# A change to a kernel

A Trainium2 kernel in Tile for eight cores. Each change is traced through the code before it is run; then its result is given, and at the end why.

## The inputs

From the reference program:

~~~python
kernel_name = 'mk_adaln_d1_jaxref_r8_ee359a'
~~~

The reference program's inputs, by name, type and shape, before any split over the cores:

~~~text
L0_attn_x: bfloat16 [4, 256, 512]
L0_attn_Wq: bfloat16 [512, 512]
L0_attn_Wk: bfloat16 [512, 128]
L0_attn_Wv: bfloat16 [512, 128]
L0_attn_Wo: bfloat16 [512, 512]
L0_ffn_w12: bfloat16 [1024, 512]
L0_ffn_b12: bfloat16 [1024]
L0_ffn_w3: bfloat16 [512, 512]
L0_ffn_b3: bfloat16 [512]
L0_c: bfloat16 [4, 512]
L0_wmod: bfloat16 [512, 3072]
~~~

## The kernel

This version passes the check below.

~~~python
import numpy as np
import ml_dtypes
import concourse.bass as bass
from concourse import mybir
from concourse.libnrt import (
    TRN2_NUM_CORES_PER_NODE,
    PhysicalAddress,
    get_dma_mask_from_physical,
    logical_to_physical_core_id,
)
A = mybir.ActivationFunctionType
O = mybir.AluOpType
BF = mybir.dt.bfloat16
F32 = mybir.dt.float32
CORES = ("core_a", "core_b", "hbm")
GROUPS = [list(range(8))]
def input_shard_spec():
    return {
        "L0_attn_x": (("core_a", "core_b"), None, None),
        "L0_ffn_w12": (CORES, None),
        "L0_ffn_w3": (CORES, None),
        "L0_wmod": (None, CORES),
    }
def _consts():
    inv = 1.0 / 10000.0 ** (np.arange(0, 16, 2) / 16.0)
    rot = np.zeros((128, 128), np.float32)
    for j in range(4):
        b = 32 * j
        for r in range(8):
            for a, c in ((r, r), (r + 24, r), (r + 8, r + 8), (r + 16, r + 8),
                         (r + 8, r + 16), (r + 16, r + 16), (r, r + 24), (r + 24, r + 24)):
                rot[b + a, b + c] = 1.0
    perm = np.zeros((2, 128, 256), np.float32)
    rest = np.zeros((2, 128, 256 + 128 + 128), np.float32)
    for h in range(2):
        order = [np.arange(64) + 64 * blk for blk in (h, 1 - h, 3 - h, 2 + h)]
        t0 = np.concatenate(order[:2])
        t1 = np.concatenate(order[2:])
        tok = np.concatenate([t0, t1])
        ang = tok[None, :] * inv[:, None]
        cos, sin = np.cos(ang), np.sin(ang)
        rest[h, :, 0:256] = np.tile(np.concatenate([cos, cos, sin, -sin], 0), (4, 1))
        for k, t in enumerate((t0, t1)):
            perm[h, t - 128 * k, 128 * k + np.arange(128)] = 1.0
            rest[h, :, 256 + 64 * k:320 + 64 * k] = t[:, None] <= t[None, :64]
        rest[h, :, 384:512] = rot
    return perm.astype(ml_dtypes.bfloat16), rest.astype(ml_dtypes.bfloat16)
def kernel(tc, ins, outs):
    E = mybir.EngineType
    with (
        tc.sbuf_pool(name="sb", bufs=1) as sb,
        tc.psum_pool(name="ps", bufs=1) as ps,
        tc.manual_schedule(engines={E.PE, E.Activation, E.DVE, E.Pool, E.SP}),
    ):
        _body(tc, ins, outs, sb, ps)
def _body(tc, ins, outs, sb, ps):
    nc = tc.nc
    E = mybir.EngineType
    pe, dve, act, pool, sp = nc.tensor, nc.vector, nc.scalar, nc.gpsimd, nc.sync
    ins = {k: v[tuple(slice(None) for _ in v.shape)] for k, v in ins.items()}
    x, out = ins["L0_attn_x"], outs[0][:, :, :]
    cperm, crest = _consts()
    cperm = nc.inline_tensor(cperm, name="adaln_perm")
    crest = nc.inline_tensor(crest, name="adaln_rest")
    def T(name, shape, dt=BF, **kw):
        return sb.tile(shape, dt, name=name, **kw)
    def S(name, dt=F32):
        return ps.tile([128, 2, 512 if dt is F32 else 1024], dt, tag="S", bufs=2, name=name)
    def OB(name, shape, dt=F32):
        return ps.tile(list(shape), dt, tag="o", bufs=2, name=name)
    def TB(name, shape, dt=F32):
        return ps.tile(list(shape), dt, tag="t", bufs=2, name=name)
    ones = T("ones", [128, 512])
    onef = T("onef", [128, 1], F32)
    eps = T("eps", [128, 1], F32)
    vz = T("vz", [128, 2, 8, 48])
    oz = T("oz", [128, 48])
    every = [T(f"every{b}", [128, 7, 512]) for b in range(1)]
    ident = T("ident", [128, 128])
    sel = T("sel", [8, 8, 128])
    c16 = T("c16", [16, 128])
    wm = T("wm", [128, 4, 384])
    xt = [T(f"x{k}", [128, 512]) for k in range(2)]
    pmt = T("pmt", [128, 256])
    cst = T("cst", [128, 512])
    wk = T("wk", [128, 4, 128])
    wv = T("wv", [128, 4, 128])
    wq = [T(f"wq{s}", [128, 4, 256]) for s in range(2)]
    wo = T("wo", [128, 4, 512])
    w12s = T("w12s", [128, 512])
    w3s = T("w3s", [64, 512])
    b12 = T("b12", [1, 1024])
    b3 = T("b3", [1, 512])
    kp = "(c p) f -> p c f"
    wmd = ins["L0_wmod"].rearrange(kp, p=128)
    wqd = ins["L0_attn_Wq"].rearrange(kp, p=128)
    sp.dma_start(out=c16[:], in_=ins["L0_c"].rearrange("b (c p) -> (b c) p", p=128))
    sp.dma_start(out=xt[0][:], in_=x[0, 0:128, :])
    sp.dma_start(out=xt[1][:], in_=x[0, 128:256, :])
    sp.dma_start(out=wm[:, 0:2], in_=wmd[:, 0:2])
    sp.dma_start(out=wm[:, 2:4], in_=wmd[:, 2:4])
    sp.dma_start(out=wk[:], in_=ins["L0_attn_Wk"].rearrange(kp, p=128))
    sp.dma_start(out=wq[0][:], in_=wqd[:, :, 0:256])
    act.preload_act_table_set("exp_and_others")
    pid = act.partition_id()
    h01 = pid % 2
    act.dma_start(out=pmt[:], in_=cperm[bass.ds(h01, 1), :, :].rearrange("o p f -> (o p) f"))
    rope = cst[:, 0:256]
    mask = [cst[:, 256:320], cst[:, 320:384]]
    rotP = cst[:, 384:512]
    perm = [pmt[:, 0:128], pmt[:, 128:256]]
    dve.memset(ones[:], 1.0)
    pool.affine_select(out=ident[:], in_=ones[:, 0:128], pattern=[[-1, 128]], compare_op=O.is_equal,
                       fill=0.0, base=0, channel_multiplier=1)
    pool.memset(eps[:], 1e-5)
    pool.memset(onef[:], 1.0)
    pool.memset(vz[:], 0.0)
    pool.memset(oz[:], 0.0)
    pool.memset(oz[:, 16:32], 1.0)
    pool.tensor_copy(sel[:], ident[0:8, 0:8].unsqueeze(2).to_broadcast([8, 8, 128]))
    early = S("early")
    def warm(n, cols=512):
        for _ in range(n):
            pe.matmul(early[:, 0, 0:cols], ones[:, 0:128], ones[:, 0:cols], start=True, stop=True)
    warm(4)
    th = T("th", [16, 128], F32)
    sc16 = T("sc16", [16, 128])
    sct = T("sct", [128, 4, 4])
    act.activation(th[:], c16[:], A.Tanh, scale=0.5)
    act.preload_act_table_set("natural_log_exp_and_others")
    dve.scalar_tensor_tensor(sc16[:], th[:], 1.0, c16[:], op0=O.add, op1=O.mult)
    pct = TB("pct", (128, 16), BF)
    pe.transpose(pct[:], sc16[:], ident[0:16, 0:16])
    mv = [T(f"mv{k}", [128, 2], F32) for k in range(3)]
    rs = [T(f"rs{k}", [128, 1], F32) for k in range(3)]
    hn = [T(f"hn{k}", [128, 512]) for k in range(2)]
    def stats(k, srcs):
        st = T(f"st{k}", [128, len(srcs), 6], F32)
        for i, src in enumerate(srcs):
            dve.bn_stats(st[:, i, :], src)
        dve.bn_aggr(mv[k][:], st[:].rearrange("p n s -> p (n s)"))
    def rstd(k):
        act.activation(rs[k][:], mv[k][:, 1:2], A.Ln, bias=eps[:, 0:1])
        act.activation(rs[k][:], rs[k][:], A.Exp, scale=-0.5)
    def norm_x(k):
        dve.tensor_scalar(hn[k][:], xt[k][:], mv[k][:, 0:1], rs[k][:, 0:1], op0=O.subtract, op1=O.mult)
    stats(0, [xt[0][:]])
    dve.tensor_copy(sct[:], pct[:].rearrange("p (b c) -> p c b", b=4))
    rstd(0)
    stats(1, [xt[1][:]])
    norm_x(0)
    warm(3)
    pm = TB("pm", (128, 3, 4))
    def pm_mm(k):
        for j in range(3):
            pe.matmul(pm[:, j, :], wm[:, k, 128 * j:128 * (j + 1)], sct[:, k, :], start=k == 0 and j == 0, stop=k == 3,
                      skip_group_check=True)
    pm_mm(0)
    pm_mm(1)
    warm(1)
    pm_mm(2)
    pm_mm(3)
    act.activation(rs[1][:], mv[1][:, 1:2], A.Ln, bias=eps[:, 0:1])
    msend = T("msend", [128, 8, 3], F32)
    for h in range(2):
        act.activation(msend[:].rearrange("p (b h) j -> p b h j", h=2)[:, :, h, :],
                       pm[:].rearrange("p j b -> p b j"), A.Copy, scale=0.5)
    act.activation(rs[1][:], rs[1][:], A.Exp, scale=-0.5)
    norm_x(1)
    act.copy(wq[1][0:1, 0, 0:1], msend[0:1, 0, 0:1])
    act.dma_start(out=cst[:], in_=crest[bass.ds(h01, 1), :, :].rearrange("o p f -> (o p) f"))
    sp.dma_start(out=wq[1][:], in_=wqd[:, :, 256:512])
    sp.dma_start(out=wv[:], in_=ins["L0_attn_Wv"].rearrange(kp, p=128))
    sp.dma_start(out=w12s[:], in_=ins["L0_ffn_w12"])
    sp.dma_start(out=w3s[:], in_=ins["L0_ffn_w3"])
    wod = ins["L0_attn_Wo"].rearrange("(s a i d) f -> s i a d f", s=2, a=8, i=2, d=16)
    for s in range(2):
        for i in range(2):
            sp.dma_start(out=wo[:, 2 * s + i, :], in_=wod[s, i])
    sp.dma_start(out=b12[:], in_=ins["L0_ffn_b12"].unsqueeze(0))
    sp.dma_start(out=b3[:], in_=ins["L0_ffn_b3"].unsqueeze(0))
    modr = T("modr", [128, 8, 3], F32)
    with tc.collective(replica_groups=GROUPS, shared_outs=[modr[:]], sems=1) as cc:
        (recv,) = cc.sems
        inc = cc.remote_dma_broadcast_einops(modr[:], msend[:], remote_sem=recv, rearrange="R p S f -> S p R f")
        cc.wait_inc(recv, inc, acquire=[modr[:]])
    mod = modr[:].rearrange("p r j -> p (r j)")
    sa, ca, ga, sb_, cb, gb = (mod[:, 4 * i:4 * i + 4] for i in range(6))
    wk2 = T("wk2", [128, 4, 8, 2, 16])
    wq2 = T("wq2", [128, 4, 2, 4, 4, 2, 16])
    wk5 = wk[:].rearrange("p c (g d) -> p c g d", g=8)
    wq6 = [w[:].rearrange("p c (j i d) -> p c i j d", j=4, i=4) for w in wq]
    wkd = wk2[:].rearrange("p c (s j) a d -> p c s (j a d)", s=2)
    wqd_ = wq2[:].rearrange("p c s i j a d -> p c s i (j a d)")
    def dupq(eng, c, s):
        eng.tensor_copy(wq2[:, c, s], wq6[s][:, c].unsqueeze(3).to_broadcast([128, 4, 4, 2, 16]))
    phT = [OB("phT", (128, 2, 256), BF) for _ in range(2)]
    phf = [phT[f // 2][:, f % 2, :] for f in range(4)]
    for k in range(2):
        for f in range(4):
            pe.transpose(phf[f][:, 128 * k:128 * (k + 1)], hn[k][:, 128 * f:128 * (f + 1)], perm[k])
        warm(1, 256)
    warm(1, 256)
    ca1 = T("ca1", [128, 4], F32)
    hT = T("hT", [128, 4, 256])
    dve.tensor_scalar(ca1[:], ca, 1.0, None, op0=O.add)
    cb1 = T("cb1", [128, 4], F32)
    sg = T("sg", [128, 2, 4], F32)
    ab = T("ab", [128, 2, 4], F32)
    gc = T("gc", [128, 8])
    gT = T("gT", [8, 128])
    gbc = []
    gab = mod.rearrange("p (k f) -> p k f", f=4)[:, 2:6:3, :]
    def mod_h(eng, f):
        if eng is act:
            act.activation(hT[:, f, :], phf[f], A.Identity, scale=ca1[:, f:f + 1], bias=sa[:, f:f + 1])
        else:
            dve.tensor_scalar(hT[:, f, :], phf[f], ca1[:, f:f + 1], sa[:, f:f + 1], op0=O.mult, op1=O.add)
    def gate_rows(n):
        pg = TB("pg", (128, 512))
        for f in range(4):
            pe.matmul(pg[:, 128 * f:128 * (f + 1)], sel[:, 4 * n + f, :], gT[:], start=True, stop=True)
        g = T(f"gbc{n}", [128, 512])
        act.copy(g[:], pg[:])
        gbc.append(g)
    mod_h(dve, 0)
    mod_h(act, 2)
    mod_h(dve, 1)
    mod_h(act, 3)
    dve.tensor_copy(wk2[:], wk5.unsqueeze(3).to_broadcast([128, 4, 8, 2, 16]))
    dve.tensor_scalar(sg[:], gab, 0.0, 0.5, op0=O.is_ge, op1=O.subtract)
    dve.tensor_tensor(ab[:], gab, sg[:], op=O.mult)
    dve.scalar_tensor_tensor(gc[:].rearrange("p (k f) -> p k f", k=2), ab[:], 0.125, sg[:], op0=O.max, op1=O.mult)
    pgt = TB("pgt", (8, 128), BF)
    pe.transpose(pgt[:], gc[:], ident[:])
    dve.tensor_scalar(gT[:], pgt[:], 4.0, None, op0=O.mult)
    gate_rows(0)
    gate_rows(1)
    dupq(pool, 1, 0)
    dupq(pool, 3, 0)
    pool.tensor_scalar(cb1[:], cb, 1.0, None, op0=O.add)
    dupq(dve, 0, 0)
    dupq(dve, 2, 0)
    kcs = T("kcs", [128, 2, 256])
    krT = T("krT", [128, 2, 256])
    qT = [T(f"qT{s}", [128, 4, 128]) for s in range(2)]
    qown = hT[:].rearrange("p c (k t) -> p c k t", k=2)[:, :, :, 0:64]
    rq = rope.rearrange("p (k t) -> p k t", k=2)[:, :, 0:64].unsqueeze(1).to_broadcast([128, 2, 2, 64])
    pk = [None, None]
    pq = [[None, None], [None, None]]
    forder = (0, 2, 1, 3)
    zorder = (0, 1, 2, 3)
    def k_mm(s):
        pk[s] = OB("pk", (128, 256))
        for n, c in enumerate(forder):
            pe.matmul(pk[s][:], wkd[:, c, s], hT[:, c, :], start=n == 0, stop=n == 3)
    def k_rope(s):
        dve.tensor_tensor(kcs[:, s, :], pk[s][:], rope, op=O.mult)
    def k_rot(s):
        pr = OB("pr", (128, 256))
        pe.matmul(pr[:], rotP, kcs[:, s, :], start=True, stop=True)
        if s:
            dve.tensor_copy(krT[:, s, :], pr[:])
        else:
            act.copy(krT[:, s, :], pr[:])
    def q_mm(s, b, ap):
        for i in range(2):
            for n, c in enumerate(forder):
                pe.matmul(ap[:, 128 * i:128 * i + 128].rearrange("p (k t) -> p k t", k=2), wqd_[:, c, s, 2 * b + i],
                          qown[:, c], start=n == 0, stop=n == 3)
        pq[s][b] = ap
    def q_rope(s, b):
        dve.tensor_tensor(qT[s][:, 2 * b:2 * b + 2, :].rearrange("p i (k t) -> p i k t", k=2),
                          pq[s][b].rearrange("p (i k t) -> p i k t", i=2, k=2), rq, op=O.mult)
    k_mm(0)
    k_rope(0)
    pqa = S("pqa")
    q_mm(0, 0, pqa[:, 0, 0:256])
    q_rope(0, 0)
    q_mm(0, 1, early[:, 1, 0:256])
    q_rope(0, 1)
    k_rot(0)
    k_mm(1)
    k_rope(1)
    et = {}
    oT = T("oT", [128, 2, 256])
    oL = [None, None]
    lnl = T("lnl", [128, 2, 256], F32)
    def scores0(u):
        s, j0 = divmod(2 * u, 4)
        t0 = S("t0")
        for d in range(2):
            j = j0 + d
            r = slice(32 * j, 32 * j + 32)
            pe.matmul(t0[:, d, :], krT[r, s, 0:128], qT[s][r], start=True, stop=True, tile_position=(32 * j, 0))
        e0 = T("e0", [128, 8, 128], bufs=4)
        act.activation(e0[:].rearrange("p (d i) t -> p d (i t)", d=2), t0[:], A.Exp, scale=0.25)
        et[u] = [e0]
    def scores1(u):
        s, j0 = divmod(2 * u, 4)
        t1 = [TB("t1", (128, 256)) for _ in range(2)]
        for d in range(2):
            j = j0 + d
            r = slice(32 * j, 32 * j + 32)
            pe.matmul(t1[d][:], krT[r, s, 128:256], qT[s][r, :, 64:128], start=True, stop=True,
                      tile_position=(32 * j, 0))
        e1 = T("e1", [128, 8, 64], bufs=4)
        for d in range(2):
            act.activation(e1[:, 4 * d:4 * d + 4, :].rearrange("p i t -> p (i t)"), t1[d][:], A.Exp, scale=0.25)
        et[u].append(e1)
    def mask0(u):
        e0 = et[u][0]
        dve.tensor_tensor(e0[:, :, 0:64], e0[:, :, 0:64], mask[0].unsqueeze(1).to_broadcast([128, 8, 64]), op=O.mult)
    def mask1(u):
        e1 = et[u][1]
        dve.tensor_tensor(e1[:], e1[:], mask[1].unsqueeze(1).to_broadcast([128, 8, 64]), op=O.mult)
    def pvs(u):
        e0, e1 = et[u]
        s, j0 = divmod(2 * u, 4)
        if oL[s] is None:
            oL[s] = OB("oL", (128, 2, 256))
        for kt in range(2):
            for hh in range(2):
                z = slice(16 - 16 * hh, 48 - 16 * hh)
                for w in range(2):
                    for d in range(2):
                        j = j0 + d
                        o = oL[s][32 * j:32 * j + 32, w, :].rearrange("p (i q) -> p i q", i=2)
                        i0 = 4 * d + 2 * hh
                        rhs = e1[:, i0:i0 + 2, :] if kt else e0[:, i0:i0 + 2, :]
                        lhsT = oz[:, z] if w else vz[:, kt, 4 * s + j, z]
                        pe.matmul(o[:, :, 64:128] if kt else o, lhsT, rhs, start=kt == 0 and hh == 0 and w == 0,
                                  stop=kt == 1 and hh == 1, tile_position=(0, 32 * j), skip_group_check=True)
    def norm(s):
        rl = T("rl", [128, 256], F32, bufs=2)
        act.activation(lnl[:, s, :], oL[s][:, 1, :], A.Ln)
        for i in range(2):
            c = slice(128 * i, 128 * i + 128)
            act.activation(rl[:, c], lnl[:, s, c], A.Exp, scale=-1.0)
            dve.tensor_tensor(oT[:, s, c], oL[s][:, 0, c], rl[:, c], op=O.mult)
    wog = T("wog", [128, 4, 512])
    w3g = T("w3g", [128, 4, 512])
    b3g = T("b3g", [1, 512])
    for c in range(2):
        dupq(pool, c, 1)
    scores0(0)
    dupq(dve, 2, 1)
    dupq(dve, 3, 1)
    scores1(0)
    scores0(1)
    k_rot(1)
    pv = OB("pv", (128, 2, 128))
    for k in range(2):
        for c in range(4):
            pe.matmul(pv[:, k, :], hT[:, c, 128 * k:128 * (k + 1)], wv[:, c, :], start=c == 0, stop=c == 3)
    dve.tensor_copy(vz[:, :, :, 16:32], pv[:].rearrange("p k (g d) -> p k g d", g=8))
    pq1 = [OB("pq1", (128, 256)) for _ in range(2)]
    q_mm(1, 0, pq1[0][:])
    q_mm(1, 1, pq1[1][:])
    mask0(0)
    q_rope(1, 0)
    q_rope(1, 1)
    scores1(1)
    pw = OB("pw", (128, 768), BF)
    for c in range(4):
        pe.transpose(pw[:, 128 * c:128 * (c + 1)], w12s[:, 128 * c:128 * (c + 1)], ident[:])
    for c in range(4):
        pe.transpose(pw[:, 512 + 64 * c:512 + 64 * (c + 1)], w3s[:, 128 * c:128 * (c + 1)], ident[0:64, 0:64])
    for c in range(2):
        pool.tensor_tensor(wog[:, c, :], wo[:, c, :], gbc[0][:], op=O.mult)
    dve.tensor_tensor(b3g[:], b3[:], gbc[1][0:1, :], op=O.mult)
    wsend = T("wsend", [128, 768])
    mask1(0)
    scores0(2)
    dve.tensor_copy(wsend[:], pw[:])
    scores1(2)
    mask0(1)
    pvs(0)
    mask1(1)
    scores0(3)
    wall = T("wall", [128, 8, 768])
    with tc.collective(replica_groups=GROUPS, shared_outs=[wall[:]], sems=1) as cc:
        (recv,) = cc.sems
        inc = cc.remote_dma_broadcast_einops(wall[:], wsend[:], remote_sem=recv, repeat="R p f -> S p R f")
        cc.wait_inc(recv, inc, acquire=[wall[:]])
    w12T = wall[:, :, 0:512].rearrange("p r (c m) -> p r c m", c=4)
    w3T = wall[:, :, 512:768].rearrange("p r (c n) -> p r c n", c=4)
    for c in range(2, 4):
        pool.tensor_tensor(wog[:, c, :], wo[:, c, :], gbc[0][:], op=O.mult)
    pool.memset(every[0][:], 0.0)
    def w3_gate(eng, c):
        eng.tensor_tensor(w3g[:, c, :].rearrange("p (r n) -> p r n", r=8), w3T[:, :, c, :],
                          gbc[1][:].rearrange("p (r n) -> p r n", r=8), op=O.mult)
    w3_gate(pool, 0)
    w3_gate(pool, 1)
    pvs(1)
    mask0(2)
    scores1(3)
    mask1(2)
    px = [TB("px", (128, 256)) for _ in range(2)]
    def x_mm(px):
        for b in range(2):
            pe.matmul(px[b][0:64, :], perm[0][:, 0:64], xt[0][:, 256 * b:256 * (b + 1)], start=True, stop=False,
                      skip_group_check=True)
            pe.matmul(px[b][64:128, :], perm[1][:, 0:64], xt[1][:, 256 * b:256 * (b + 1)], start=True, stop=False,
                      skip_group_check=True)
    def wo_mm(px, c, stop=False):
        for b in range(2):
            pe.matmul(px[b][:], oT[:, c // 2, 128 * (c % 2):128 * (c % 2) + 128], wog[:, c, 256 * b:256 * (b + 1)],
                      start=False, stop=stop, skip_group_check=True)
    pvs(2)
    mask0(3)
    mask1(3)
    norm(0)
    x_mm(px)
    pvs(3)
    wo_mm(px, 0)
    wo_mm(px, 1)
    norm(1)
    wo_mm(px, 2)
    wo_mm(px, 3, True)
    w3_gate(dve, 2)
    okc = T("okc", [128, 1], F32)
    bad = T("bad", [1, 1], mybir.dt.int32)
    def check():
        sq = T("sq", [128, 512], F32)
        flat = lnl[:].rearrange("p s q -> p (s q)")
        dve.tensor_tensor(sq[:], flat, flat, op=O.mult)
        dve.tensor_scalar(sq[:], sq[:], 3600.0, 0.0, op0=O.is_le, op1=O.add, accum_out=okc[:])
    def check_sum():
        pc = OB("pc", (1, 1))
        pe.matmul(pc[:], okc[:], onef[:], start=True, stop=True)
        dve.tensor_scalar(bad[:], pc[:], 65536.0, None, op0=O.not_equal)
    def safe_attention():
        pmx = TB("pmx", (128, 128), BF)
        nm = T("nm", [128, 256], F32)
        pe.transpose(pmx[:], cst[:, 256:384], ident[:])
        dve.memset(nm[0:64, 128:256], -1e30)
        dve.memset(nm[64:128, 0:128], 0.0)
        dve.tensor_scalar(nm[0:64, 0:128], pmx[0:64, :], 1.0, 1e30, op0=O.subtract, op1=O.mult)
        dve.tensor_scalar(nm[64:128, 128:256], pmx[64:128, :], 1.0, 1e30, op0=O.subtract, op1=O.mult)
        on = T("on", [128, 2, 2, 4, 2, 16])
        for h in range(32):
            s, j, hh, ii = h // 16, h // 4 % 4, h // 2 % 2, h % 2
            r = slice(32 * j, 32 * j + 32)
            p = S("psafe")
            pe.matmul(p[:, 0, 0:256], qT[s][r, h % 4, :], krT[r, s, :], start=True, stop=True,
                      tile_position=(32 * j, 0))
            sm = T("sm", [128, 256], F32, bufs=2)
            mx = T("mx", [128, 1], F32, bufs=2)
            ls = T("ls", [128, 1], F32, bufs=2)
            es = T("es", [128, 256], bufs=2)
            eT = T("eT", [128, 2, 128], bufs=2)
            dve.tensor_tensor(sm[:], p[:, 0, 0:256], nm[:], op=O.add)
            dve.reduce_max(mx[:], sm[:], axis=mybir.AxisListType.X)
            dve.tensor_scalar(mx[:], mx[:], -0.25, None, op0=O.mult)
            act.activation(es[:], sm[:], A.Exp, scale=0.25, bias=mx[:, 0:1], accum_out=ls[:])
            pT = TB("pT", (128, 2, 128), BF)
            for kt in range(2):
                pe.transpose(pT[:, kt, :], es[:, 128 * kt:128 * kt + 128], ident[:])
            dve.tensor_copy(eT[:], pT[:])
            po = OB("po", (128, 16))
            for kt in range(2):
                pe.matmul(po[:], eT[:, kt, :], vz[:, kt, 4 * s + j, 16:32], start=kt == 0, stop=kt == 1)
            dve.reciprocal(ls[:], ls[:])
            dve.tensor_scalar(on[:, s, ii, j, hh, :], po[:], ls[:, 0:1], None, op0=O.mult)
        for s in range(2):
            for ii in range(2):
                pT = TB("pT", (128, 2, 128), BF)
                pe.transpose(pT[:, 0, :], on[:, s, ii].rearrange("p j h d -> p (j h d)"), ident[:])
                dve.tensor_copy(oT[:, s, 128 * ii:128 * ii + 128], pT[:, 0, :])
    res = T("res", [128, 512])
    def rest(px, guarded):
        pz = [S("pz") for _ in range(2)]
        def warm2(n, cols=512):
            for _ in range(n):
                pe.matmul(pz[0][:, 0, 0:cols], ones[:, 0:128], ones[:, 0:cols], start=True, stop=True)
        warm2(5)
        h2 = T("h2", [128, 512])
        stats(2, [px[b][:] for b in range(2)])
        nm2 = T("nm2", [128, 1], F32)
        act.activation(rs[2][:], mv[2][:, 1:2], A.Ln, bias=eps[:, 0:1])
        act.activation(rs[2][:], rs[2][:], A.Exp, scale=-0.5)
        h2T = T("h2T", [128, 4, 128])
        if guarded:
            w3_gate(dve, 3)
        dve.scalar_tensor_tensor(nm2[:], mv[2][:, 0:1], -1.0, rs[2][:], op0=O.mult, op1=O.mult)
        dve.tensor_scalar(h2[:, 0:256], px[0][:], mv[2][:, 0:1], rs[2][:, 0:1], op0=O.subtract, op1=O.mult)
        act.activation(h2[:, 256:512], px[1][:], A.Identity, scale=rs[2][:, 0:1], bias=nm2[:, 0:1])
        act.preload_act_table(A.Silu)
        ph2 = [OB("ph2", (128, 2, 128), BF) for _ in range(2)]
        pf2 = [ph2[f // 2][:, f % 2, :] for f in range(4)]
        def zreg(r):
            return pz[(r % 4) // 2][:, r // 4, 128 * (r % 2):128 * (r % 2) + 128]
        def z_mm(r, c, stop):
            pe.matmul(zreg(r), w12T[:, r, c, :], h2T[:, c, :], start=False, stop=stop, skip_group_check=True)
        for r in range(8):
            pe.matmul(zreg(r), b12[0:1, 128 * r:128 * (r + 1)], ones[0:1, 0:128], start=r % 2 == 0, stop=False,
                      skip_group_check=True)
        for f in range(4):
            pe.transpose(pf2[f], h2[:, 128 * f:128 * (f + 1)], ident[:])
        for f in zorder:
            if f == 9:
                act.activation(h2T[:, f, :], pf2[f], A.Identity, scale=cb1[:, f:f + 1], bias=sb_[:, f:f + 1])
            else:
                dve.tensor_scalar(h2T[:, f, :], pf2[f], cb1[:, f:f + 1], sb_[:, f:f + 1], op0=O.mult, op1=O.add)
        if guarded:
            check()
        x4T = T("x4T", [128, 4, 128])
        rorder = (0, 1, 4, 5, 2, 3, 6, 7)
        for c in zorder[:2]:
            for r in rorder:
                z_mm(r, c, False)
        for a in range(2):
            for r in rorder[4 * a:4 * a + 4]:
                for c in zorder[2:]:
                    z_mm(r, c, c == 3)
            sil = T("sil", [128, 256], F32, bufs=2)
            act.activation(sil[:], pz[a][:, 0, 0:256], A.Silu)
            if guarded and a == 1:
                check_sum()
            dve.tensor_tensor(x4T[:, 2 * a:2 * a + 2, :].rearrange("p u q -> p (u q)"), pz[a][:, 1, 0:256], sil[:],
                              op=O.mult)
        for b in range(2):
            pe.matmul(px[b][:], ones[0:1, 0:128], b3g[:, 256 * b:256 * b + 256], start=False, stop=False,
                      skip_group_check=True)
        flag = None
        if guarded:
            flag = nc.values_load(bad[0:1, 0:1], engines=[E.PE, E.Activation, E.DVE], min_val=0, max_val=1)
        for a in range(2):
            for b in range(2):
                for c in (2 * a, 2 * a + 1):
                    pe.matmul(px[b][:], x4T[:, c, :], w3g[:, c, 256 * b:256 * b + 256], start=False, stop=c == 3,
                              skip_group_check=True)
        act.copy(res[:, 0:256], px[0][:])
        dve.tensor_copy(res[:, 256:512], px[1][:])
        return flag
    flag = rest(px, True)
    with tc.If(flag > 0):
        safe_attention()
        px = [TB("px", (128, 256)) for _ in range(2)]
        x_mm(px)
        for c in range(4):
            wo_mm(px, c, c == 3)
        rest(px, False)
    full = slice(0, 512)
    pieces = [(n, full if n else slice(256 * b, 256 * b + 256), slice(32 * n, 32 * n + 32))
              for n in range(4) for b in range(1 if n else 2)]
    with tc.collective(replica_groups=GROUPS, shared_outs=[e[:] for e in every], sems=4) as cc:
        recv = cc.sems
        for arm in tc.SwitchCoreId([E.Pool], n=2 * TRN2_NUM_CORES_PER_NODE):
            rank = arm.logical % 8
            root = logical_to_physical_core_id(arm.logical - rank, arm.node_id_4, trn_type="TRN2")
            if rank:
                pa = PhysicalAddress.from_phys(root)
                mask_e = get_dma_mask_from_physical(arm.pa.phys, root)
                for n, c, p in pieces:
                    cc.remote_dma(every[0][p, rank - 1, c], res[p, c], remote_sem=recv[n], pid=pa.pnc,
                                  routing_id=pa.rid, dma_engine_mask=mask_e)
            else:
                cc.wait_entry_barrier(synchronizes=[])
                total = 0
                for r in range(1, 8):
                    src = logical_to_physical_core_id(arm.logical + r, arm.node_id_4, trn_type="TRN2")
                    total += bin(get_dma_mask_from_physical(src, root)).count("1")
                for n in range(4):
                    cc.wait_inc(recv[n], total if n else 2 * total, acquire=[every[0][32 * n:32 * n + 32]])
    act.dma_start(out=out[0, 0:64, :], in_=res[0:64, :])
    act.dma_start(out=out[0, 192:256, :], in_=res[64:128, :])
    for n in range(4):
        p = slice(32 * n, 32 * n + 32)
        r0 = 64 + 32 * n
        r1 = 32 * n + (128 if n > 1 else 0)
        sp.dma_start(out=out[:, r0:r0 + 32, :].rearrange("b p f -> p b f"), in_=every[0][p, 0:7:2, :])
        act.dma_start(out=out[1:4, r1:r1 + 32, :].rearrange("b p f -> p b f"), in_=every[0][p, 1:7:2, :])
~~~

## The check

Each version is built for the chip and then run in the instruction-level simulator with its race detector on. The run must end, and the outputs must be finite and agree with the reference within bounds. A version can fail by a data race, a semaphore race, a deadlock, NaN or inf, wrong values, a read of memory that it has not written, or a refusal by the build. The simulator fills memory that was never written with NaN and refuses most reads of bytes that still belong to an earlier tile. Tile gives a tile its slot at its first write; tiles of one tag take their slots in the order in which the code first writes them, while other ready work may be reordered; a deadlock over slots is found when the kernel is built.

## Change 1, to the kernel above

~~~diff
--- before.py
+++ after.py
@@ -99,12 +99,11 @@
     sp.dma_start(out=xt[1][:], in_=x[0, 128:256, :])
     sp.dma_start(out=wm[:, 0:2], in_=wmd[:, 0:2])
     sp.dma_start(out=wm[:, 2:4], in_=wmd[:, 2:4])
-    sp.dma_start(out=wk[:], in_=ins["L0_attn_Wk"].rearrange(kp, p=128))
+    pid = sp.partition_id()
+    h01 = pid % 2
+    sp.dma_start(out=pmt[:], in_=cperm[bass.ds(h01, 1), :, :].rearrange("o p f -> (o p) f"))
     sp.dma_start(out=wq[0][:], in_=wqd[:, :, 0:256])
     act.preload_act_table_set("exp_and_others")
-    pid = act.partition_id()
-    h01 = pid % 2
-    act.dma_start(out=pmt[:], in_=cperm[bass.ds(h01, 1), :, :].rearrange("o p f -> (o p) f"))
     rope = cst[:, 0:256]
     mask = [cst[:, 256:320], cst[:, 320:384]]
     rotP = cst[:, 384:512]
@@ -128,6 +127,7 @@
     sct = T("sct", [128, 4, 4])
     act.activation(th[:], c16[:], A.Tanh, scale=0.5)
     act.preload_act_table_set("natural_log_exp_and_others")
+    act.dma_start(out=wk[:], in_=ins["L0_attn_Wk"].rearrange(kp, p=128))
     dve.scalar_tensor_tensor(sc16[:], th[:], 1.0, c16[:], op0=O.add, op1=O.mult)
     pct = TB("pct", (128, 16), BF)
     pe.transpose(pct[:], sc16[:], ident[0:16, 0:16])
@@ -161,14 +161,17 @@
     pm_mm(2)
     pm_mm(3)
     act.activation(rs[1][:], mv[1][:, 1:2], A.Ln, bias=eps[:, 0:1])
+    wk2 = T("wk2", [128, 4, 8, 2, 16])
+    wk5 = wk[:].rearrange("p c (g d) -> p c g d", g=8)
     msend = T("msend", [128, 8, 3], F32)
     for h in range(2):
         act.activation(msend[:].rearrange("p (b h) j -> p b h j", h=2)[:, :, h, :],
                        pm[:].rearrange("p j b -> p b j"), A.Copy, scale=0.5)
     act.activation(rs[1][:], rs[1][:], A.Exp, scale=-0.5)
     norm_x(1)
-    act.copy(wq[1][0:1, 0, 0:1], msend[0:1, 0, 0:1])
-    act.dma_start(out=cst[:], in_=crest[bass.ds(h01, 1), :, :].rearrange("o p f -> (o p) f"))
+    dve.tensor_copy(wk2[:], wk5.unsqueeze(3).to_broadcast([128, 4, 8, 2, 16]))
+    act.copy(cst[0:1, 0:1], msend[0:1, 0, 0:1])
+    sp.dma_start(out=cst[:], in_=crest[bass.ds(h01, 1), :, :].rearrange("o p f -> (o p) f"))
     sp.dma_start(out=wq[1][:], in_=wqd[:, :, 256:512])
     sp.dma_start(out=wv[:], in_=ins["L0_attn_Wv"].rearrange(kp, p=128))
     sp.dma_start(out=w12s[:], in_=ins["L0_ffn_w12"])
@@ -186,9 +189,7 @@
         cc.wait_inc(recv, inc, acquire=[modr[:]])
     mod = modr[:].rearrange("p r j -> p (r j)")
     sa, ca, ga, sb_, cb, gb = (mod[:, 4 * i:4 * i + 4] for i in range(6))
-    wk2 = T("wk2", [128, 4, 8, 2, 16])
     wq2 = T("wq2", [128, 4, 2, 4, 4, 2, 16])
-    wk5 = wk[:].rearrange("p c (g d) -> p c g d", g=8)
     wq6 = [w[:].rearrange("p c (j i d) -> p c i j d", j=4, i=4) for w in wq]
     wkd = wk2[:].rearrange("p c (s j) a d -> p c s (j a d)", s=2)
     wqd_ = wq2[:].rearrange("p c s i j a d -> p c s i (j a d)")
@@ -227,20 +228,15 @@
     mod_h(act, 2)
     mod_h(dve, 1)
     mod_h(act, 3)
-    dve.tensor_copy(wk2[:], wk5.unsqueeze(3).to_broadcast([128, 4, 8, 2, 16]))
+    gate_rows(0)
+    dupq(pool, 1, 0)
+    pool.tensor_scalar(cb1[:], cb, 1.0, None, op0=O.add)
     dve.tensor_scalar(sg[:], gab, 0.0, 0.5, op0=O.is_ge, op1=O.subtract)
+    dupq(dve, 0, 0)
     dve.tensor_tensor(ab[:], gab, sg[:], op=O.mult)
+    dupq(dve, 2, 0)
     dve.scalar_tensor_tensor(gc[:].rearrange("p (k f) -> p k f", k=2), ab[:], 0.125, sg[:], op0=O.max, op1=O.mult)
-    pgt = TB("pgt", (8, 128), BF)
-    pe.transpose(pgt[:], gc[:], ident[:])
-    dve.tensor_scalar(gT[:], pgt[:], 4.0, None, op0=O.mult)
-    gate_rows(0)
-    gate_rows(1)
-    dupq(pool, 1, 0)
     dupq(pool, 3, 0)
-    pool.tensor_scalar(cb1[:], cb, 1.0, None, op0=O.add)
-    dupq(dve, 0, 0)
-    dupq(dve, 2, 0)
     kcs = T("kcs", [128, 2, 256])
     krT = T("krT", [128, 2, 256])
     qT = [T(f"qT{s}", [128, 4, 128]) for s in range(2)]
@@ -275,13 +271,18 @@
     k_mm(0)
     k_rope(0)
     pqa = S("pqa")
+    pgt = TB("pgt", (8, 128), BF)
+    pe.transpose(pgt[:], gc[:], ident[:])
+    dve.tensor_scalar(gT[:], pgt[:], 4.0, None, op0=O.mult)
     q_mm(0, 0, pqa[:, 0, 0:256])
     q_rope(0, 0)
+    gate_rows(0)
     q_mm(0, 1, early[:, 1, 0:256])
     q_rope(0, 1)
     k_rot(0)
     k_mm(1)
     k_rope(1)
+    gate_rows(1)
     et = {}
     oT = T("oT", [128, 2, 256])
     oL = [None, None]
~~~

### Trace

1. Hunks in order.
 - Loads: `wk` leaves the SP queue. `pid`/`h01` move to SP, and `pmt` is loaded by SP.
 - After the second table preload: `act.dma_start(out=wk[:]...)`.
 - `wk2`/`wk5` are made earlier and the DVE copy into `wk2` follows `norm_x(1)`. The pacing copy now writes `cst[0:1, 0:1]`, and `cst` is loaded by SP.
 - The old definitions of `wk2`/`wk5` go.
 - After `mod_h(act, 3)`: a `gate_rows(0)` is added, the `pgt` transpose, the `gT` write and both old `gate_rows` go, and the `dupq` calls are interleaved.
 - After `pqa`: `pgt`, the transpose and the `gT` write, then `gate_rows(0)` after `q_rope(0, 0)` and `gate_rows(1)` after `k_rope(1)`. Tags touched: "t", `gbc0`, `gbc1`.

2. Is `h01` legal on SP? It is now `sp.partition_id() % 2`, and both `bass.ds(h01, 1)` users, `pmt` and `cst`, are `sp.dma_start`. No ACT line still uses it. HWDGE issue from SP or ACT is legal for plain copies. This closes.

3. Is `wk` written before `wk2` reads it? `act.dma_start(out=wk[:]...)` stands before `dve.tensor_copy(wk2[:], wk5...)`. Tile tracks that read after write and emits the semaphore. `wk2` is then read by `k_mm` through `wkd`, whose definition follows. This closes.

4. Does the pacing copy spoil `cst`? ACT writes one element, then the DMA overwrites all of [128, 512], a tracked write after write. Readers `rope`, `mask` and `rotP` come later. `wq[1]` loses its one-element write, but its DMA fills it all. This closes.

5. DVE order: `sg`, `dupq(dve, 0, 0)`, `ab`, `dupq(dve, 2, 0)`, `gc`. The sources are `gab`, `wq[0]`, `sg` and `ab`, each written earlier. `cb1` on Pool reads SBUF `mod`. This closes.

6. What does the first `gate_rows(0)` read? Its matmuls use `sel[:, 4 * n + f, :]` and `gT[:]`. The only write of `gT` is `dve.tensor_scalar(gT[:], pgt[:], 4.0, ...)`, now after `pqa = S("pqa")`. That needs `pe.transpose(pgt[:], gc[:], ident[:])`, which stands later on PE than these matmuls. So at the first trip, f = 0, `gT` has no writer and, as slots are given at first write, no slot. Nothing earlier in the body fills it.

7. How many calls are there now? Three: n = 0, 0, 1. `gbc.append(g)` gives `gbc[0]` = the first `gbc0` tile, `gbc[1]` = the second `gbc0` tile, `gbc[2]` = `gbc1`. Users index only 0 and 1, so `w3_gate` and `b3g` would take the attention gate in place of the ffn gate. Values would be wrong if the run reached that point.

8. Can both `gbc0` tiles live? `T(f"gbc{n}", ...)` in pool `sb` has `bufs=1`, and no tag is given, so the name serves as the tag, as with `rl` and `e0`, which pass their own `bufs`. The second tile is first written by `act.copy(g[:], pg[:])` in the call after `q_rope(0, 0)`. It needs the slot of the first tile, which is released after its last reader: `pool.tensor_tensor(wog[:, c, :], wo[:, c, :], gbc[0][:], ...)` for c = 0, 1 and, after the second collective, c = 2, 3.

9. Can those Pool readers finish before that ACT copy? c = 2, 3 stand behind the broadcast of `wsend` and its wait. `wsend` comes from `pw`, whose PE transposes stand after `scores0(0)` in program order. `scores0(0)` reads `krT[r, 0, ...]`, written by `act.copy(krT[:, s, :], pr[:])` in `k_rot(0)`. That ACT copy stands after the second `gbc0` copy. `tc.manual_schedule` names PE, Activation, DVE, Pool and SP, so these orders are the written ones. The loop closes: the ACT copy waits for Pool c = 3, Pool for the collective, the collective for PE, and PE for a later ACT copy. This is a cycle.

10. PSUM tag "t": `pg`, `pgt`, `pg`, `pg` rotate over two slots, and each is read right after being filled. No extra cycle arises there by itself.

11. Ranking: the `gbc0` cycle stands on every schedule and is over a slot, so it should be found at build, before any simulated read. The early `gT` read is equally certain and could be named first if the builder rejects a read ahead of any write; with a slot given only at first write, it too leaves PE waiting on a DVE write that lies behind PE. Wrong gate indices rank last. The forecast is a deadlock, with an unwritten read as the near alternative.

Verdict before the run: it deadlocks (chance of passing: 2 in 100).

### Result

The version deadlocked.

~~~text
concourse.bass_interp.DeadlockException: Deadlock detected!
Tile gbc0_287 (needed by I-288, InstTensorCopy from kernel.py::225) is waiting for a slot of tag 'gbc0' (without tag= or offset=, a tile's tag is its name) of pool 'sb' (bufs=1); all of that tag's slots are held by gbc0_249.
If the tiles on a line above must be live at the same time, raise bufs= for their tag or give some of them another tag.
Core 0, ins I-300, InstTensorCopy from kernel.py::261 deadlocked waiting for instruction I-288, InstTensorCopy from kernel.py::225 to start in instruction I-300
Core 0, ins I-313, InstTensorCopy from kernel.py::225 deadlocked waiting for instruction I-300, InstTensorCopy from kernel.py::261 to start in instruction I-313
Core 0, ins I-322, InstMatmult from kernel.py::296 deadlocked waiting for instruction I-300, InstTensorCopy from kernel.py::261 to complete in instruction I-322
Core 0, ins I-323, InstMatmult from kernel.py::296 deadlocked waiting for instruction I-300, InstTensorCopy from kernel.py::261 to complete in instruction I-323
Core 0, ins I-323, InstMatmult from kernel.py::296 deadlocked waiting for instruction I-322, InstMatmult from kernel.py::296 to start in instruction I-323
Core 0, ins I-325, InstActivation from kernel.py::298 deadlocked waiting for instruction I-322, InstMatmult from kernel.py::296 to complete in instruction I-325
Core 0, ins I-325, InstActivation from kernel.py::298 deadlocked waiting for instruction I-323, InstMatmult from kernel.py::296 to complete in instruction I-325
Core 0, ins I-325, InstActivation from kernel.py::298 deadlocked waiting for instruction I-313, InstTensorCopy from kernel.py::225 to start in instruction I-325
Core 0, ins I-330, InstMatmult from kernel.py::306 deadlocked waiting for instruction I-300, InstTensorCopy from kernel.py::261 to complete in instruction I-330
Core 0, ins I-330, InstMatmult from kernel.py::306 deadlocked waiting for instruction I-323, InstMatmult fr
~~~

## Trying a fix

Steps 8 and 9 found this fault: I-288 is the second gbc0 copy, waiting for the one slot that gbc0_249 holds, and I-300 is k_rot(0)'s copy behind it. The added gate_rows(0) after mod_h(act, 3) must go; it also causes steps 6 and 7.

~~~diff
--- before.py
+++ after.py
@@ -229,5 +229,4 @@
     mod_h(dve, 1)
     mod_h(act, 3)
-    gate_rows(0)
     dupq(pool, 1, 0)
     pool.tensor_scalar(cb1[:], cb, 1.0, None, op0=O.add)
~~~

One call per gate remains, so each gbc tile has its own slot, gbc[0] and gbc[1] regain their meanings, and every gT read follows its write. The risk is a fault hidden behind the deadlock, in the moved loads or in the later pgt. Tag "t" now runs pct, pm, pgt, pg, pg, and each wait points to earlier work. The wk, pmt and cst reads are tracked, so a pass is likely. Chance of passing: 94 in 100.

The patched version passed the check.

The run confirms that the patched version orders, ends and gives values within bounds in the simulator; it was not run on a chip. The patch cures the fault and adds no order. It gives up only the first, repeated `gate_rows(0)`; the later placement of both gates stays. Deleting the call after `q_rope(0, 0)` instead would leave `gT` read before its write. No moved load was tested alone.

## Why change 1 failed

A tile made without `tag=` or `offset=` takes its name as its tag, and with `bufs=1` a second tile of that name gets the slot only after the last use of the first. The message states the tag rule, and the pool is declared with `bufs=1`. Before the change `gate_rows` ran once for each gate, after the write of `gT`, so neither name was used twice.

On a chip. The build stops while the instructions are being ordered, so no program exists and nothing reaches a chip.

The trace in hindsight. The forecast and its main cause were right; steps 8 and 9 decided it. False in step 9: the words "and its wait", and "Pool for the collective" so far as it means that wait. `cc.wait_inc` holds no engine by default, and the `wog` products do not read `wall`, so likely the broadcast's send holds Pool; its engine is not printed. False in step 11: the early `gT` read "too leaves PE waiting on a DVE write that lies behind PE". The message shows the first gate tile holding its slot, given at first write, so the first gate copy, which follows the matmuls reading `gT`, was already ordered. That read did not stop the build. The wrong gate index of step 7 is sound from the code, but was not run; the patched version has one call per gate and its values pass.

To carry over. When a change adds or moves a call that creates a tile, count the tiles of that tag, which is the name if no tag is given. Where they outnumber `bufs`, check whether the last use of the tile that holds the slot can be reached without the first write of the tile that waits for it.
